# A change to a kernel

A Trainium2 kernel in raw Bass. Each change is traced through the code before it is run; then its result is given, and at the end why.

## The inputs

From the reference program:

~~~python
kernel_name = 'mk_adaln_d1_jaxref_r8_7c14a1'
~~~

The reference program's inputs, by name, type and shape:

~~~text
L0_attn_x: float32 [8, 512, 128]
L0_attn_A: float32 [64, 64]
L0_attn_Bw: float32 [64, 128]
L0_attn_Bb: float32 [64]
L0_attn_Cw: float32 [128, 64]
L0_attn_Cb: float32 [128]
L0_attn_Dw: float32 [128, 128]
L0_attn_Db: float32 [128]
L0_attn_W_ih: float32 [384, 128]
L0_attn_b_ih: float32 [384]
L0_attn_W_hh: float32 [384, 128]
L0_attn_b_hh: float32 [384]
L0_attn_proj_w: float32 [128, 128]
L0_attn_proj_b: float32 [128]
L0_attn_gate_w: float32 [2, 128]
L0_attn_gate_b: float32 [2]
L0_ffn_gate_w: float32 [8, 128]
L0_ffn_w1: float32 [8, 128, 512]
L0_ffn_b1: float32 [8, 512]
L0_ffn_w2: float32 [8, 512, 128]
L0_ffn_b2: float32 [8, 128]
L0_c: float32 [8, 128]
L0_wmod: float32 [128, 768]
~~~

## The kernel

This version passes the check below. Parts that the changes do not touch are left out, as marked.

~~~python
import concourse.bass as bass
from concourse import mybir
from contextlib import ExitStack
F32 = mybir.dt.float32
BF16 = mybir.dt.bfloat16
I32 = mybir.dt.int32
U32 = mybir.dt.uint32
ALU = mybir.AluOpType
ACT = mybir.ActivationFunctionType
AX = mybir.AxisListType
P = 128
B = 8
T = 16
NT = 32
SSM = 64
E = 8
FC = 4
EPS = 1e-5
BANK = 512
COLS = 64
S_WIDE = 128
KB = 3
W_HH, W_IH, W_B, W_DG = 0, 3 * P, 6 * P, 7 * P
W_PROJ = W_DG + P + 2
W_ROUTE = W_PROJ + P
W_MOD = W_ROUTE + E
W_ALL = W_MOD + 6 * P
BI_ALL = 2 * P + 2
CB_N, CB_IH, CB_HH = 0, 2, 5
CB_ALL = 8
C_ID, C_SCORE = 0, P
C_ALL = C_SCORE + E
Y_S, Y_G, Y_R = 0, P, P + 2
SEED_STEPS = 5
WG_R, WG_Z, WG_N, WG_M = 0, P, 2 * P, 3 * P
WG_PARTS = 4
BIAS_STEPS = 9
SIZE = [6, 7, 7, 6, 5]
NG = len(SIZE)
FIRST = [sum(SIZE[:k]) for k in range(NG)]
GMAX = max(SIZE)
SMAX = GMAX + E - 1
SLOT0 = [sum(SIZE[:k]) + k * (E - 1) for k in range(NG + 1)]
NSLOT = SLOT0[NG]
ORDER = [("slot", n) for n in range(SLOT0[NG - 1])]
for i in range(SIZE[-1] + E - 1):
    ORDER.append(("slot", SLOT0[NG - 1] + i))
    if i % 4 == 3 and i // 4 < 2:
        ORDER.append(("expert", i // 4))
ORDER += [("expert", e) for e in range(sum(what == "expert" for what, _ in ORDER), E)]
SLOT_OF = {i: n for i, (what, n) in enumerate(ORDER) if what == "slot"}
EXPERT_OF = {i: n for i, (what, n) in enumerate(ORDER) if what == "expert"}
DISPATCH_STEPS = 10
PLACE_STEPS = 5
ROUTE_STEPS = 6
BLOCKS = -(-(E * GMAX + E - 1) // FC) * FC
NBUF = 7
ND = 4
RING = 12
NO = 4
W_EXP = 2 * FC * P + FC + P
ENDED = (2, 2, 0, 0, 0, 0, 0, 0, 0, 1, 1, 0, 0, 0, 1, 0)
NEXT = (0, 0, 0, 0, 0, 0, 0, 1, 1, 0, 0, 1, 1, 1, 0, 0)
ROOM = 2
PICK = ("ABCXD", "BDCAX")
DVE_COST = (270, 215)
DVE_ROOM = (0, 0, 0, 215, 0, 270, 270, 0, 215, 0, 0, 0, 0, 270, 270, 215)
DVE_EARLY = {2: 15, 4: 15, 9: 23, 10: 23}
ACT_ROOM = (1, 1, 1, 1, 2, 1, 2, 1, 1, 1, 2, 2, 1, 1, 2, 2)
def taken(u):
    return (ENDED[u % T] if u >= T else 0) + (NEXT[u % T] if u < (NT - 1) * T else 0)
def group_of_tile(j):
    return max(k for k in range(NG) if FIRST[k] <= j)
FIXED0 = SLOT0[NG - 1]
EXTRA0 = FIXED0 + E
def fixed_expert(n):
    return n - FIXED0 if FIXED0 <= n < EXTRA0 else None
def turn(n):
    return n if n < FIXED0 else n - E
def slot_of_turn(q):
    return q if q < FIXED0 else q + E
def group_of_slot(n):
    return max(k for k in range(NG) if SLOT0[k] <= n)
def last_tile(k):
    return FIRST[k] + SIZE[k] - 1
NS = FIRST[-1] + SIZE[-1]
def place_at(j, n):
    if n < 2:
        return (j + 2) * T - 1
    return (j + 2) * T + (n - 2 if j + 2 < NT else 0)
def dispatch_at(k, n):
    at = (last_tile(k) + 2) * T
    return at + (2 + n if at < NT * T else 13 + n // 2)
def scatter_at(j):
    return (j + 2) * T + (4 if j + 2 < NT else 0)
def rows_at(k):
    return dispatch_at(k, DISPATCH_STEPS - 1) + 1
def order_of_units(k):
    first, end = SLOT0[k], SLOT0[k + 1] if k < NG - 1 else len(ORDER)
    todo = [("X", first, 0)]
    for n in range(first, end):
        todo += [("A", n, 0), ("A", n, 1)]
        if n > first:
            todo += [("B", n - 1, 0), ("B", n - 1, 1)]
        if k == NG - 1 and n + 1 in SLOT_OF:
            todo += [("X", n + 1, 0)]
        todo += [("C", n, 0), ("C", n, 1)]
        if k < NG - 1 and n + 1 < end:
            todo += [("X", n + 1, 0)]
        todo += [("D", n, 0), ("D", n, 1)]
    return todo + [("B", end - 1, 0), ("B", end - 1, 1)]
def schedule():
    at, on_act, ready, act_ops, dve_used, relu_open = {}, set(), {}, {}, {}, set()
    def may(event, u, place):
        return event in ready and ready[event] <= (u, place)
    def ok(unit, u, place, first):
        kind, n, h = unit
        new = n == first
        if kind == "X":
            return new or may(("C", n - 1, 0), u, place)
        if kind == "A":
            return may(("X", n, 0), u, place) and (new or (may(("C", n - 1, h), u, place) and ("D", n - 1, h) in ready))
        if kind == "C":
            return may(("A", n, h), u, place) and ("A", n, 1) in ready and (new or ("B", n - 1, h) in ready)
        if kind == "D":
            return may(("A", n, h), u, place) and (new or may(("B", n - 1, 1), u, place))
        return may(("C", n, h), u, place) and ("D", n, 1) in ready
    def dve_room(u):
        return 270 if u // T < DVE_EARLY.get(u % T, 0) else DVE_ROOM[u % T]
    def home(unit, u, place):
        kind, n, h = unit
        if kind == "D" or unit[0::2] == ("B", 0):
            return "PE"
        if (kind == "B" or kind != "X" and h) and dve_used.get(u, 0) + DVE_COST[kind == "B"] <= dve_room(u):
            return "DVE"
        if kind != "B" and act_ops.get(u + (place > 0), 0) < ACT_ROOM[(u + (place > 0)) % T]:
            return "ACT"
        return None
    u = 0
    for k in range(NG - 1):
        first, end = SLOT0[k], SLOT0[k + 1]
        head = {"X": [], "A": [], "B": [], "C": [], "D": []}
        for unit in order_of_units(k):
            head[unit[0]].append(unit)
        u = max(rows_at(k) + 4, u)
        while any(head.values()) and u < NT * T:
            place = 0
            while place < ROOM - taken(u):
                for kind in PICK[place > 0]:
                    unit = head[kind][0] if head[kind] else None
                    where = home(unit, u, place) if unit and ok(unit, u, place, first) else None
                    if where:
                        break
                else:
                    break
                head[kind].pop(0)
                at.setdefault(u, []).append(unit)
                ready[unit] = (u, place + 1)
                if where == "ACT":
                    act_ops[u + (place > 0)] = act_ops.get(u + (place > 0), 0) + 1
                    ready[unit] = (u + (place > 0) + 1, 0)
                    if unit[2]:
                        on_act.add(unit)
                if where == "DVE":
                    dve_used[u] = dve_used.get(u, 0) + DVE_COST[kind == "B"]
                    ready[unit] = (u + 1, 1)
                if kind in "AC" and unit[2]:
                    relu_open.update(range(u, ready[unit][0] + ready[unit][1]))
                place += 1
            u += 1
    def room(u):
        return 3 if u < NT * T + T else 2
    u, used = NT * T, 0
    for k in range(NG):
        if k < NG - 1 and rows_at(k) + 4 > u:
            u, used = rows_at(k) + 4, 0
        for i, what in enumerate(order_of_units(k)):
            if what in ready:
                continue
            if i == 1:
                u, used = u + 1, 0
            while used >= room(u):
                u, used = u + 1, 0
            at.setdefault(u, []).append(what)
            used += 1
            if k < NG - 1 and what[0] in "AC" and what[2]:
                on_act.add(what)
    return at, on_act, relu_open
def pre_steps():
    pre, rstd = {}, {}
    for j in range(1, NT):
        at = (j - 1) * T
        steps = (at + 2, at + 3, at + 4, at + 5) if j < 3 else (at - 7, at - 6, at, at + 1)
        for part, u in enumerate(steps):
            pre.setdefault(u, []).append((j, part))
        rstd.setdefault(steps[1], []).append(j)
    return pre, rstd
PRE_AT, RSTD_AT = pre_steps()
UNITS, ON_ACT, RELU_OPEN = schedule()
Y_STEP = {SLOT_OF[i]: u for u, what in UNITS.items() for kind, i, second in what
          if kind == "B" and second and i in SLOT_OF}
Y_AT = {u: n for n, u in Y_STEP.items()}
def final_steps():
    gather, final, u, f = {}, {}, 0, 0
    for k in range(NG):
        done = Y_STEP[SLOT0[k + 1] - 1]
        for i in range(SIZE[k]):
            u = max(u + 1, done + 4)
            if u < NT * T:
                u += min((14 - u) % T, (5 - u) % T if k >= 2 else T)
            if u >= NT * T:
                u = max(u, gather[FIRST[k] + i - 1] + (9 if k < NG - 1 else 3), NT * T + 13)
            gather[FIRST[k] + i] = u
            f = max(f + 1, u + (4 if u < NT * T else 12), NT * T + 18 if u + 4 >= NT * T else 0)
            final[FIRST[k] + i] = f
    return gather, final
GATHER_AT, FINAL_AT = final_steps()
OUT_AT = {j: u + (0 if u + 2 > NT * T else 2 if u % T == 2 else 1) for j, u in FINAL_AT.items()}
TAIL = NT * T + 1
TAIL_X = TAIL + 1
X_STEP = {SLOT_OF[i]: u for u, what in UNITS.items() for kind, i, second in what if kind == "X"}
U_END = max(max(FINAL_AT.values()), max(UNITS)) + 4
def adaln_kernel(nc, x, silu_in, weights, ssm_weights, w1, b1, w2, b2, col_bias, bias_a, bias_b,
                 bias_const, const, out):
    ctx = ExitStack()
    with ctx:
        def sb(name, shape, dt=F32):
            return ctx.enter_context(nc.sbuf_tensor(name, shape, dt))
        def bank(name):
            return ctx.enter_context(nc.psum_tensor(name, [P, 512], F32))
        def sem(name):
            return ctx.enter_context(nc.semaphore(name))
        x_sb = sb("x_sb", [P, NT * P])
        w_sb = sb("w_sb", [P, W_ALL])
        ws_sb = sb("ws_sb", [P, 2 * P])
        w_all = sb("w_all", [P, E, W_EXP])
        wx = sb("wx", [P, NBUF, W_EXP])
        wx1, wx2 = wx[:, :, 0:FC * P], wx[:, :, FC * P:2 * FC * P]
# ... lines 239 to 299 left out
        before = sb("before", [P, P], BF16)
# ... lines 301 to 319 left out
        expert = sb("expert", [P, NG, SMAX], I32)
# ... lines 321 to 330 left out
        gate = sb("gate", [P, E])
        acc = sb("acc", [P, P])
        nz_bank = [bank("nz_bank0"), bank("nz_bank1")]
        rs_bank = [bank("rs_bank0"), bank("rs_bank1")]
        hid_bank = [bank("hid_bank_a"), bank("hid_bank_b")]
        y_bank = bank("y_bank")
        work = bank("work")
        rows = [nc.dram_tensor(f"rows{g}", (BLOCKS * P, P), F32) for g in range(3)]
# ... lines 339 to 352 left out
        r_seeded, n_seeded, z_seeded, s_seeded, seed_step = (
            sem("r_seeded"), sem("n_seeded"), sem("z_seeded"), sem("s_seeded"), sem("seed_step"))
        pre_n_ready, hs_ready, tanh_ready, h_ready = (
            sem("pre_n_ready"), sem("hs_ready"), sem("tanh_ready"), sem("h_ready"))
        ve1_done, ve2_done, rs1_ready, rs2_ready = sem("ve1_done"), sem("ve2_done"), sem("rs1_ready"), sem("rs2_ready")
        ln1_step, h1_ready = sem("ln1_step"), sem("h1_ready")
# ... lines 359 to 362 left out
        h2_ready, h2T_filled, h2T_ready = sem("h2_ready"), sem("h2T_filled"), sem("h2T_ready")
        logits_filled, lmax_done, ld_ready, sp_ready = (
            sem("logits_filled"), sem("lmax_done"), sem("ld_ready"), sem("sp_ready"))
        route_step, prob_done, onehot_ready = sem("route_step"), sem("prob_done"), sem("onehot_ready")
        iota_set, tables_set = sem("iota_set"), sem("tables_set")
# ... lines 368 to 375 left out
        w1a_ready, w1b_ready, relu_a_ready, relu_b_ready = (
            sem("w1a_ready"), sem("w1b_ready"), sem("relu_a_ready"), sem("relu_b_ready"))
        gate_ready, acc_step = sem("gate_ready"), sem("acc_step")
        w2_done, y_ready, fin_step, o_ready, stored = (
            sem("w2_done"), sem("y_ready"), sem("fin_step"), sem("o_ready"),
            [sem(f"stored{b}") for b in range(NO)])
        def ge(eng, s, n):
            if n > 0:
                eng.wait_ge(s, n)
        def exists(tile):
            return 0 <= tile < NT
        def steps(step):
            for u in range(U_END):
                step(u, u // T, u // T % 2, u % T)
        def below(n, b, m):
            return len(range(b, n, m)) if n > b else 0
        def r_cols(q, t, width=B):
            return rs_bank[q][:, t * B:t * B + width]
        def s_cols(g, width=B):
            return rs_bank[g // T % 2][0:SSM, P + g % T * B:P + g % T * B + width]
        def n_pairs(q, t, width=B):
            return nz_bank[q][:, 2 * t * B:2 * (t * B + width)].rearrange("p (b k) -> p b k", k=2)
        def z_cols(q, t, width=B):
            return nz_bank[1 - q][:, 2 * P + t * B:2 * P + t * B + width]
        def blocks(k):
            return rows[k % 3].ap().rearrange("(s p) d -> p s d", p=P)
        def rows_bank(n):
            return hid_bank[0][:, P:2 * P] if X_STEP[n] < TAIL_X else rs_bank[0][:, 0:P]
        def bias1(i, chunk):
            if i in EXPERT_OF:
                return w_all[:, EXPERT_OF[i], 2 * FC * P + chunk:2 * FC * P + chunk + 1]
            n = SLOT_OF[i]
            if fixed_expert(n) is not None:
                return w_all[:, fixed_expert(n), 2 * FC * P + chunk:2 * FC * P + chunk + 1]
            return bx1[:, turn(n) % NBUF, chunk:chunk + 1]
        def dense_y(e):
            return (nz_bank[0], nz_bank[1], rs_bank[0], rs_bank[1])[e % ND][:, 0:P]
        mod_sa, mod_ca, mod_ga, mod_sb, mod_cb, mod_gb = (mod[:, k * P:(k + 1) * P] for k in range(6))
        ident = const_sb[:, C_ID:C_ID + P]
        ones_tok = ones_bf[:, :]
        block = ctx.enter_context(nc.Block())
        @block.sync
        def _(eng):
            eng.dma_start(ct_sb[:, :], silu_in[:, :]).then_inc(c_loaded, 16)
            eng.dma_start(x_sb[:, 0:2 * P], x[:, 0:2 * P]).then_inc(x0_loaded, 16)
            eng.dma_start(cb_sb[:, :], col_bias[:, :]).then_inc(s_loaded, 16)
            eng.dma_start(const_sb[:, :], const[:, :]).then_inc(s_loaded, 16)
            eng.dma_start(w_sb[:, 0:W_MOD], weights[:, 0:W_MOD]).then_inc(w_loaded, 16)
            eng.wait_ge(ws_cleared, 1)
            eng.dma_start(ws_sb[0:SSM, 0:SSM], ssm_weights[:, 0:SSM]).then_inc(w_loaded, 16)
            eng.dma_start(ws_sb[0:SSM, P:2 * P], ssm_weights[:, SSM:SSM + P]).then_inc(w_loaded, 16)
            eng.dma_start(ba_sb[:, :], bias_a[:, :]).then_inc(bias_loaded, 16)
            eng.dma_start(bb_sb[:, :], bias_b[:, :]).then_inc(bias_loaded, 16)
            eng.dma_start(bc_sb[:, :], bias_const[:, :]).then_inc(bias_loaded, 16)
            eng.dma_start(x_sb[:, 2 * P:], x[:, 2 * P:]).then_inc(x_loaded, 16)
# ... lines 431 to 434 left out
            def zero_rows(g):
                eng.dma_start(rows[g].ap().rearrange("(p s r) d -> p s (r d)", p=P, r=FC),
                              zeros[:, :].unsqueeze(1).to_broadcast([P, BLOCKS // FC, BANK])
                              ).then_inc(rows_zeroed[g], 16)
            zero_rows(0)
            block_of = {}
            def load_expert(n):
                k, q = group_of_slot(n), turn(n)
                b, s = q % NBUF, q - SLOT0[k]
                if q >= NBUF:
                    ge(eng, y_ready, slot_of_turn(q - NBUF) + 1)
                eng.wait_ge(dispatch, DISPATCH_STEPS * (k + 1))
                if n == 0:
                    eng.wait_ge(w_all_loaded, 64)
                e = eng.value_load(expert[0:1, k, s:s + 1], min_val=0, max_val=E - 1)
                eng.dma_start(wx[:, b:b + 1, :], w_all[:, bass.ds(e, 1), :]).then_inc(wx_loaded[b], 16)
                if s == 0 and k < NG - 1:
                    eng.wait_ge(scattered[k % 3], 16 * sum(SIZE[i] for i in range(k % 3, k + 1, 3)))
                at = block_of[n] = eng.value_load(place[0:1, k, s:s + 1], min_val=0, max_val=BLOCKS - 1)
                if n >= EXTRA0:
# ... lines 455 to 458 left out
            def load_fixed(n):
                k = NG - 1
                if n == FIXED0:
                    eng.wait_ge(scattered[k % 3], 16 * sum(SIZE[i] for i in range(k % 3, k + 1, 3)))
                at = fixed_expert(n) * GMAX
                eng.dma_start(xs_last[:, n - FIXED0:n - FIXED0 + 1, :],
                              blocks(k)[:, at:at + 1, :]).then_inc(last_loaded[n - FIXED0], 16)
            def store_y(n):
                k, b = group_of_slot(n), n % NBUF
                ge(eng, y_ready, n + 1)
                at = block_of.pop(n) if fixed_expert(n) is None else fixed_expert(n) * GMAX
                eng.dma_start(blocks(k)[:, bass.ds(at, 1), :], y_sb[:, b:b + 1, :]).then_inc(y_stored[b], 16)
            load_at = {}
            for n in range(NSLOT):
                if fixed_expert(n) is not None:
                    continue
                at, q = rows_at(group_of_slot(n)), turn(n)
                if q >= NBUF:
                    at = max(at, Y_STEP[slot_of_turn(q - NBUF)] + 1)
                load_at.setdefault(at, []).append(n)
            def step(u, c, q, t):
# ... lines 480 to 497 left out
        def _(eng):
# ... lines 499 to 510 left out
            def rstd(j, mv, ve, rs, step, ve_done, ready):
                ge(eng, step, 3 * j + 2)
                ge(eng, ready, j)
                nc.gpsimd.tensor_tensor(ve[:, :], mv[:, 1:2], eps[:, :], ALU.add).then_inc(ve_done, 1)
                ge(eng, ve_done, j + 1)
                nc.gpsimd.tensor_tensor(rs[:, :], ve[:, :], half[:, :], ALU.pow).then_inc(ready, 1)
            def index(tensor, j):
                return bass.IndirectOffsetOnAxis(ap=tensor[:, j:j + 1], axis=0)
            def scatter(j):
                k = group_of_tile(j)
                if j == FIRST[k]:
                    eng.wait_ge(rows_zeroed[k % 3], 16)
                    if k >= 3:
                        for b in range(4):
                            ge(eng, yg_loaded[b], 16 * below(FIRST[k - 2], b, 4))
                eng.wait_ge(placed, PLACE_STEPS * (j + 1))
                nc.gpsimd.indirect_dma_start(rows[k % 3].ap(), index(pos, j),
                                             h2_ring[:, j % RING, :], None).then_inc(scattered[k % 3], 16)
            def gather(j):
                k = group_of_tile(j)
                for b in range(NBUF):
                    ge(eng, y_stored[b], 16 * below(SLOT0[k + 1], b, NBUF))
                ge(eng, o_ready, j - 3)
                nc.gpsimd.indirect_dma_start(yg[:, j % 4, :], None,
                                             rows[k % 3].ap(), index(pos, j)).then_inc(yg_loaded[j % 4], 16)
            rstd(0, mv1, ve1, rs1, ln1_step, ve1_done, rs1_ready)
            eng.wait_ge(w_loaded, 48)
# ... lines 538 to 542 left out
            def step(u, c, q, t):
                for tile in RSTD_AT.get(u, []):
                    rstd(tile, mv1, ve1, rs1, ln1_step, ve1_done, rs1_ready)
                if t == 7 and exists(c - 1):
                    rstd(c - 1, mv2, ve2, rs2, ln2_step, ve2_done, rs2_ready)
                for j in range(NS):
                    if u == scatter_at(j):
                        ge(eng, h_ready, min(u, NT * T))
                        scatter(j)
                    if u == GATHER_AT[j]:
                        ge(eng, h_ready, min(u, NT * T))
                        gather(j)
            steps(step)
        @block.scalar
        def _(eng):
            eng.dma_start(w_sb[:, W_MOD:], weights[:, W_MOD:]).then_inc(m_loaded, 16)
            eng.wait_ge(zeros_set, 1)
            def clear(ring, first, end, width):
                nc.scalar.copy(ring[:, 1, first:end, :], zeros[:, 0:width].unsqueeze(1).to_broadcast(
                    [P, end - first, width])).then_inc(ring_cleared, 1)
            eng.wait_ge(c_loaded, 16)
            nc.scalar.activation(ct_sig[:, :], ct_sb[:, :], ACT.Silu).then_inc(ct_done, 1)
            clear(s_ring, 0, 8, S_WIDE)
            def pre_transposed(j, q):
                ge(eng, h1T_filled, j + 1)
                nc.scalar.copy(h1T[:, q, :], work[:, 0:P]).then_inc(h1T_ready, 1)
            def seed_r(q):
                nc.scalar.copy(r_cols(q, 0, P), r_seed[:, :]).then_inc(r_seeded, 1)
            def seed_s(q):
                nc.scalar.copy(rs_bank[q][:, P:2 * P], s_seed[:, :]).then_inc(s_seeded, 1)
            def seed_nh(q):
                nc.scalar.copy(n_pairs(q, 0, P)[:, :, 0], n_seed[:, :]).then_inc(n_seeded, 1)
            def copy_ni(j, q):
                ge(eng, in_filled, j + 1)
                nc.scalar.activation(n_pairs(q, 0, P)[:, :, 1], work[:, 0:P], ACT.Identity,
                                     bias=n_bias[:, 0:1]).then_inc(n_seeded, 1)
            def copy_z(j, q):
                ge(eng, iz_filled, j + 1)
                nc.scalar.activation(z_cols(q, 0, P), (work if j else y_bank)[:, 0:P], ACT.Identity,
                                     bias=gate_bias[:, 1:2]).then_inc(z_seeded, 1)
            def exponentials(j):
                ge(eng, ld_ready, j + 1)
                ge(eng, prob_done, j)
                nc.scalar.activation(sp[:, :], ld[:, :], ACT.Tanh, scale=0.5).then_inc(sp_ready, 1)
            def leaves_by_act(kind, i, second):
                return kind in "XAC" and (not second or (kind, i, second) in ON_ACT)
# ... lines 589 to 602 left out
            def step(g, c, q, t):
# ... lines 604 to 629 left out
                if exists(j):
# ... lines 631 to 634 left out
                    if t == 9:
                        ge(eng, h2T_filled, j + 1)
                        nc.scalar.copy(h2T[:, 1 - q, :], work[:, 0:P]).then_inc(h2T_ready, 1)
                    if t == 12:
                        exponentials(j)
# ... lines 640 to 661 left out
            def store_out(j):
                ge(eng, o_ready, j + 1)
                eng.dma_start(out[:, j * P:(j + 1) * P], o_sb[:, j % NO, :]).then_inc(stored[j % NO], 16)
# ... lines 665 to 671 left out
            eng.wait_ge(mod_filled, 2)
            nc.scalar.copy(mod[:, 3 * P:6 * P], nz_bank[1][:, 0:3 * P]).then_inc(mod_copied, 1)
            copy_ni(0, 0)
            ge(eng, mod_copied, 1)
# ... lines 676 to 679 left out
        def _(eng):
# ... lines 681 to 701 left out
            def pre(j, part):
                if part == 3:
                    ge(eng, h1T_filled, j)
                layer_norm(j, st1, mv1, rs1, xc1, mod_ca, mod_sa, h1[:, :], ln1_step, rs1_ready, h1_ready, part)
            def post(j, part):
                if part == 3 and j >= RING:
                    k = group_of_tile(j - RING)
                    ge(eng, scattered[k % 3], 16 * sum(SIZE[i] for i in range(k % 3, k + 1, 3)))
                layer_norm(j, st2, mv2, rs2, xc2, mod_cb, mod_sb, h2_ring[:, j % RING, :], ln2_step, rs2_ready, h2_ready,
                           part)
# ... lines 712 to 727 left out
            eng.wait_ge(mod_filled, 1)
            nc.vector.tensor_scalar(mod_ca, nz_bank[0][:, P:2 * P], 1.0, None, ALU.add).then_inc(mod_taken, 1)
            nc.vector.tensor_copy(mod_sa, nz_bank[0][:, 0:P]).then_inc(mod_taken, 1)
            eng.wait_ge(mod_taken, 1)
            pre(0, 2)
            nc.vector.tensor_copy(mod_ga, nz_bank[0][:, 2 * P:3 * P]).then_inc(mod_taken, 1)
            eng.wait_ge(mod_taken, 2)
            pre(0, 3)
# ... lines 736 to 742 left out
            def modulation(n):
# ... lines 744 to 748 left out
                if n == 2:
                    nc.vector.scalar_tensor_tensor(out=ma, in0=gates, scalar=-1.0, in1=gates,
                                                   op0=ALU.mult, op1=ALU.max).then_inc(mod_step, 1)
                if n == 3:
                    eng.wait_ge(mod_step, 3)
                    nc.vector.tensor_scalar(ma, ma, 0.25, None, ALU.max).then_inc(mod_step, 1)
                if n == 4:
                    eng.wait_ge(mod_step, 4)
# ... lines 757 to 776 left out
            def route(j, jq, t):
                if t == 10:
                    ge(eng, logits_filled, j + 1)
                    nc.vector.reduce_max(lmax[:, :], work[:, 0:E], AX.X).then_inc(lmax_done, 1)
                if t == 11:
                    ge(eng, lmax_done, j + 1)
                    nc.vector.tensor_scalar(ld[:, :], work[:, 0:E], lmax[:, 0:1], None,
                                            ALU.subtract).then_inc(ld_ready, 1)
                    ge(eng, ld_ready, j + 1)
                    nc.vector.scalar_tensor_tensor(out=score[:, :], in0=ld[:, :], scalar=0.0,
# ... lines 787 to 808 left out
            def tables(n):
                if n == 0:
                    eng.wait_ge(iota_set, 3)
                    nc.vector.tensor_scalar(before[:, :], order_i[:, :], 0.0, None, ALU.is_gt).then_inc(tables_set, 1)
                if n == 1:
                    nc.vector.tensor_copy(count[:, :], count_i[:, :]).then_inc(tables_set, 1)
                    nc.vector.tensor_copy(block_row[:, :, :].rearrange("p e i -> p (e i)"),
                                          block_i[:, :]).then_inc(tables_set, 1)
                if n == 2:
                    eng.wait_ge(tables_set, 4)
            def place_rows(j, n):
                done = PLACE_STEPS * j
                before_j = block_row[:, :, 0] if j in FIRST else next_row[:, j - 1, :]
                if n == 0:
                    ge(eng, rank_filled, j + 1)
                    ge(eng, placed, done)
                    nc.vector.tensor_tensor(row[:, :], before_j, work[:, 0:E], ALU.add).then_inc(placed, 1)
                if n == 1:
                    nc.vector.tensor_tensor(next_row[:, j, :], before_j, work[:, P:P + E], ALU.add).then_inc(placed, 1)
                if n == 2:
                    ge(eng, placed, done + 2)
# ... lines 830 to 870 left out
            def step(g, c, q, t):
# ... lines 872 to 882 left out
                if exists(c):
# ... lines 884 to 891 left out
                    nc.vector.scalar_tensor_tensor(out=h_ring[:, q, t, :], in0=mw[:, k, :], scalar=-0.5,
                                                   in1=u[:, k, :], op0=ALU.mult, op1=ALU.add).then_inc(h_ready, 1)
                j = c - 1
                if exists(j):
# ... lines 896 to 900 left out
                    if t == 3:
                        ge(eng, yr_ready, j + 1)
                        nc.vector.scalar_tensor_tensor(out=mix[:, :], in0=work[:, Y_S:Y_S + P],
                                                       scalar=g_sb[:, 0:1], in1=yr_sb[:, :],
                                                       op0=ALU.mult, op1=ALU.add).then_inc(mix_ready, 1)
# ... lines 906 to 921 left out
                if c == NT and t == 13:
                    ge(eng, prob_done, NT)
                    ge(eng, onehot_ready, NT)
                    nc.vector.tensor_scalar(gate[:, :], onehot[:, NT - 1, :], prob[:, NT - 1:NT], None,
                                            ALU.mult).then_inc(gate_ready, 1)
                if c == NT + 1 and t < E:
                    b2_e = w_all[:, t, 2 * FC * P + FC:W_EXP]
                    ge(eng, gate_ready, 1)
                    ge(eng, acc_step, t)
                    if t == 0:
                        nc.vector.tensor_scalar(acc[:, :], b2_e, gate[:, 0:1], None, ALU.mult).then_inc(acc_step, 1)
                    else:
                        nc.vector.scalar_tensor_tensor(out=acc[:, :], in0=b2_e, scalar=gate[:, t:t + 1],
                                                       in1=acc[:, :], op0=ALU.mult, op1=ALU.add).then_inc(acc_step, 1)
                if c == 0 and t < BIAS_STEPS:
                    bias_part(t)
                if c == 0 and BIAS_STEPS <= t < BIAS_STEPS + 5:
                    modulation(t - BIAS_STEPS)
                if c == 1 and t < 3:
                    tables(t)
                for i in range(NS):
                    for n in range(PLACE_STEPS):
                        if g == place_at(i, n):
                            place_rows(i, n)
                for i in range(NG):
                    for n in range(DISPATCH_STEPS):
                        if g == dispatch_at(i, n):
                            lay_out(i, n)
                for tile, part in PRE_AT.get(g, []):
                    pre(tile, part)
                for kind, i, second in UNITS.get(g, []):
                    if second and kind in "AC" and (kind, i, second) not in ON_ACT:
                        h = kind == "C"
                        ge(eng, w1b_ready, 2 * i + h + 1)
                        nc.vector.tensor_scalar(hid_b[:, h, :], hid_bank[1][:, 0:P], bias1(i, 2 * h + 1), 0.0,
                                                ALU.add, ALU.max).then_inc(relu_b_ready, 1)
                    if second and kind == "B" and i in EXPERT_OF:
                        e = EXPERT_OF[i]
                        ge(eng, w2_done, 2 * i + 2)
                        ge(eng, acc_step, E + e)
                        nc.vector.scalar_tensor_tensor(out=acc[:, :], in0=dense_y(e), scalar=gate[:, e:e + 1],
                                                       in1=acc[:, :], op0=ALU.mult, op1=ALU.add).then_inc(acc_step, 1)
                    if second and kind == "B" and i in SLOT_OF:
                        n = SLOT_OF[i]
                        ge(eng, w2_done, 2 * i + 2)
                        ge(eng, y_stored[n % NBUF], 16 * (n // NBUF))
                        b2_n = (bx2[:, turn(n) % NBUF, :] if fixed_expert(n) is None
                                else w_all[:, fixed_expert(n), 2 * FC * P + FC:W_EXP])
                        nc.vector.tensor_tensor(y_sb[:, n % NBUF, :], y_bank[:, 0:P], b2_n,
                                                ALU.add).then_inc(y_ready, 1)
                for j in range(NS):
                    if g == FINAL_AT[j]:
                        eng.wait_ge(yg_loaded[j % 4], 16 * (j // 4 + 1))
                        ge(eng, o_ready, j)
                        nc.vector.scalar_tensor_tensor(out=fin_g[:, :], in0=yg[:, j % 4, :], scalar=prob[:, j:j + 1],
                                                       in1=mod_gb, op0=ALU.mult, op1=ALU.mult).then_inc(fin_step, 1)
                    if g == OUT_AT[j]:
                        ge(eng, fin_step, j + 1)
                        ge(eng, stored[j % NO], 16 * (j // NO))
                        nc.vector.tensor_tensor(o_sb[:, j % NO, :], fin_g[:, :], x_sb[:, j * P:(j + 1) * P],
                                                ALU.add).then_inc(o_ready, 1)
            steps(step)
            j = NT - 1
            ge(eng, acc_step, 2 * E)
            ge(eng, o_ready, j)
            nc.vector.tensor_tensor(fin_g[:, :], acc[:, :], mod_gb, ALU.mult).then_inc(fin_step, 1)
            ge(eng, fin_step, j + 1)
            ge(eng, stored[j % NO], 16 * (j // NO))
            nc.vector.tensor_tensor(o_sb[:, j % NO, :], fin_g[:, :], x_sb[:, j * P:(j + 1) * P],
                                    ALU.add).then_inc(o_ready, 1)
        @block.tensor
        def _(eng):
            def mm(out, weights, moving, start, stop, skip_group_check=False):
                for c in range(0, weights.shape[1], COLS):
                    last = nc.tensor.matmul(out[c:c + COLS], weights[:, c:c + COLS], moving, start=start, stop=stop,
                                            skip_group_check=skip_group_check)
                return last
            def transpose(out, tile):
                return mm(out, tile, ident, start=True, stop=True)
            def fill(filled):
                mm(filled, zeros[:, 0:P], zeros[:, 0:filled.shape[1]], start=True, stop=True).then_inc(bank_filled, 1)
            eng.wait_ge(zeros_set, 1)
            fill(nz_bank[0][:, 0:3 * P])
            fill(nz_bank[1][:, 0:3 * P])
            fill(rs_bank[0][:, 0:2 * P])
            fill(rs_bank[1][:, 0:2 * P])
            eng.wait_ge(ct_ready, 1)
            eng.wait_ge(m_loaded, 16)
            for k in range(2):
                mm(nz_bank[k][:, 0:3 * P], ct_tok[:, :], w_sb[:, W_MOD + k * 3 * P:W_MOD + (k + 1) * 3 * P],
                   start=False, stop=True, skip_group_check=True).then_inc(mod_filled, 1)
            def pre(j, q, part):
                if part == 0:
                    ge(eng, h1_ready, j + 1)
                    transpose(work[:, 0:P], h1[:, :]).then_inc(h1T_filled, 1)
                if part == 1:
                    ge(eng, h1T_ready, j + 1)
                    mm(work[:, 0:P], w_sb[:, W_IH + 2 * P:W_IH + 3 * P], h1T[:, q, :],
                       start=True, stop=True).then_inc(in_filled, 1)
                if part == 2:
# ... lines 1022 to 1025 left out
                if part == 3:
                    if j > 0:
                        ge(eng, n_seeded, 2 * j + 2)
                    mm((work if j else y_bank)[:, 0:P], w_sb[:, W_IH + P:W_IH + 2 * P], h1T[:, q, :],
                       start=True, stop=True).then_inc(iz_filled, 1)
                if part == 4:
                    mm(rs_bank[q][0:SSM, P:2 * P], w_sb[:, W_B:W_B + SSM], h1T[:, q, :],
                       start=False, stop=True, skip_group_check=True)
            eng.wait_ge(s_loaded, 32)
# ... lines 1035 to 1039 left out
            def state_space(g, pq, pt):
                return mm(s_cols(g, S_WIDE), ws_sb[:, 0:SSM], s_ring[:, pq, pt, :],
                          start=False, stop=True, skip_group_check=True)
            def carried(g):
                q, t = g // T % 2, g % T
                if g == 1:
                    eng.wait_ge(wg_scaled, WG_PARTS)
                ge(eng, uw_ready, 2 * g - 1)
                mm(r_cols(q, t), wg[:, WG_M:WG_M + P], mw[:, (g - 1) % 2, :], start=False, stop=True, skip_group_check=True)
            def count_of(kinds, u, place):
                return sum(kind in kinds and second
                           for at, what in UNITS.items() if at <= u
                           for i, (kind, n, second) in enumerate(what) if at < u or i < place)
            def hold_clock(u, place, width):
                ge(eng, relu_b_ready, count_of("AC", u, place))
                mm(hid_bank[1][:, 0:width], ident, w_sb[:, W_MOD:W_MOD + width], start=True, stop=True)
            def unit(kind, i, second):
                h = kind in "CB"
                at = (2 * h + second) * P
                dense = i in EXPERT_OF
                e, n = EXPERT_OF.get(i), SLOT_OF.get(i)
                fixed = None if dense else fixed_expert(n)
                b = None if dense or fixed is not None else turn(n) % NBUF
                whole = dense or fixed is not None
                e = e if dense else fixed
                if kind == "X":
                    if n < FIXED0:
                        eng.wait_ge(xs_loaded[b], 16 * (n // NBUF + 1))
                    else:
                        eng.wait_ge(last_loaded[n - FIXED0], 16)
                    if X_STEP[n] < TAIL_X:
                        ge(eng, relu_a_ready, 2 * i)
                    else:
                        ge(eng, h_ready, NT * T)
                    transpose(rows_bank(n), xs_sb[:, b, :] if n < FIXED0 else xs_last[:, n - FIXED0, :]).then_inc(x_filled, 1)
                    return
                if kind in "AC":
                    if kind == "A" and not second:
                        if dense:
                            ge(eng, h2T_ready, NT)
                        else:
                            if b is not None:
                                eng.wait_ge(wx_loaded[b], 16 * (turn(n) // NBUF + 1))
                            ge(eng, xT_ready, n + 1)
                    ge(eng, (relu_a_ready, relu_b_ready)[second], 2 * i + h)
                    mm(hid_bank[second][:, 0:P], w_all[:, e, at:at + P] if whole else wx1[:, b, at:at + P],
                       h2T[:, (NT - 1) % 2, :] if dense else xT[:, n % 2, :],
                       start=True, stop=True).then_inc((w1a_ready, w1b_ready)[second], 1)
                    return
                if kind == "D" and not second:
                    if not dense:
                        ge(eng, y_ready, n)
                    elif e == 0:
                        ge(eng, hs_ready, NT * T)
                        ge(eng, h_ready, NT * T)
                    elif e >= ND:
                        ge(eng, acc_step, E + e - ND + 1)
                ge(eng, (relu_a_ready, relu_b_ready)[second], 2 * i + h + 1)
                last = mm(dense_y(e) if dense else y_bank[:, 0:P], (hid_a, hid_b)[second][:, h, :],
                          w_all[:, e, FC * P + at:FC * P + at + P] if whole else wx2[:, b, at:at + P],
                          start=kind == "D" and not second, stop=kind == "B" and second > 0)
                if second:
                    last.then_inc(w2_done, 1)
            def repeated(columns):
                return columns.unsqueeze(1).to_broadcast([P, P // E, E])
            def tile_work(c, q, t, g):
                j = c - 1
                if exists(j):
                    jq = 1 - q
                    if t == 0:
                        ge(eng, ld_ready, j)
                        ge(eng, placed, PLACE_STEPS * (j - 1) + 2)
                        mm(work[:, 0:2 * P + 2], ones_tok, bias_bf[:, :],
                           start=True, stop=False)
                        mm(work[:, 0:P + 2], h1T[:, jq, :], w_sb[:, W_DG:W_DG + P + 2], start=False, stop=False)
                    if t == 1:
                        ge(eng, h_ready, c * T)
                        mm(work[:, Y_R:Y_R + P], h_ring[:, jq, :, :].rearrange("p t b -> p (t b)"), w_sb[:, W_PROJ:W_PROJ + P],
                           start=False, stop=False)
                        ge(eng, s_hist_ready, c)
                        mm(work[:, Y_S:Y_S + P], s_hist[:, :], ws_sb[:, P:2 * P],
                           start=False, stop=True).then_inc(y_filled, 1)
                    if t == 9:
                        ge(eng, h2_ready, j + 1)
                        if exists(c + 1):
                            ge(eng, n_seeded, 2 * c + 4)
                        transpose(work[:, 0:P], h2_ring[:, j % RING, :]).then_inc(h2T_filled, 1)
                    if t == 10:
                        ge(eng, h2T_ready, j + 1)
                        mm(work[:, 0:P], h2T[:, jq, :], repeated(w_sb[:, W_ROUTE:W_ROUTE + E]),
                           start=True, stop=True).then_inc(logits_filled, 1)
                    if t == 14:
                        ge(eng, onehot_ready, c)
                        if exists(c + 1):
                            ge(eng, z_seeded, c + 2)
                        if c == 1:
                            eng.wait_ge(tables_set, 4)
                        mm(work[:, 0:P], before[:, :], repeated(onehot[:, j, :]),
                           start=True, stop=True, skip_group_check=True)
                        mm(work[:, P:2 * P], ones_bf[:, :], repeated(onehot[:, j, :]),
                           start=False, stop=True, skip_group_check=True).then_inc(rank_filled, 1)
                if exists(c + 1):
                    if t == 7:
                        ge(eng, mix_ready, c)
                        pre(c + 1, 1 - q, 0)
                    if t == 8:
                        pre(c + 1, 1 - q, 1)
                    if t == 11:
                        pre(c + 1, 1 - q, 2)
                    if t == 12:
                        pre(c + 1, 1 - q, 4)
                    if t == 13:
                        ge(eng, ld_ready, c)
                        pre(c + 1, 1 - q, 3)
            def step(g, c, q, t):
# ... lines 1155 to 1159 left out
                if exists(c):
                    k = (t - 1) % 2
                    ge(eng, uw_ready, 2 * g)
                    mm(r_cols(q, t), wg[:, WG_R:WG_R + P] if g else w_sb[:, W_HH:W_HH + P], u[:, k, :],
                       start=False, stop=True, skip_group_check=True).then_inc(r_ready, 1)
                    ge(eng, h_ready, g)
                    if g == 0:
                        ge(eng, n_seeded, 2)
                    if t == 14 and exists(c + 1):
                        ge(eng, z_seeded, c + 2)
                    mm(n_pairs(q, t), wg[:, WG_N:WG_N + P] if g else w_sb[:, W_HH + 2 * P:W_HH + 3 * P],
                       h_ring[:, pq, pt, :].unsqueeze(2).to_broadcast([P, B, 2]),
                       start=False, stop=True, skip_group_check=True).then_inc(rn_ready, 1)
                    if g == 0:
                        ge(eng, z_seeded, 1)
                    if t == 2 and exists(c + 1):
                        ge(eng, n_seeded, 2 * c + 3)
                    if t == 9 and exists(c + 1):
                        ge(eng, n_seeded, 2 * c + 4)
                    mm(z_cols(q, t), wg[:, WG_Z:WG_Z + P] if g else w_sb[:, W_HH + P:W_HH + 2 * P], h_ring[:, pq, pt, :],
                       start=False, stop=True, skip_group_check=True).then_inc(z_ready, 1)
                if t != 9:
                    tile_work(c, q, t, g)
                units = UNITS.get(g, [])
                for kind, n, second in units:
                    unit(kind, n, second)
                if t == 9:
                    tile_work(c, q, t, g)
                if exists(c):
                    room = 0 if g in RELU_OPEN else ROOM - taken(g) - len(units)
                    if room == 2:
                        hold_clock(g, len(units), 2 * P)
                    if room == 1:
                        hold_clock(g, len(units), P)
                    if g == 0:
                        ge(eng, rn_ready, 2)
                    ge(eng, hs_ready, g)
                    state_space(g, pq, pt).then_inc(s_ready, 1)
                    if exists((g + 1) // T):
                        carried(g + 1)
            steps(step)
def kernel(**inputs):
    import numpy as np
    import concourse.bacc as bacc
    from concourse.bass_utils import run_bass_kernel_spmd
    a = {k.removeprefix("L0_"): np.asarray(v) for k, v in inputs.items()}
    f32 = np.float32
    def zeros(*shape):
        return np.zeros(shape, f32)
# ... lines 1209 to 1221 left out
    def rows(*parts):
        return np.tile(np.concatenate(parts), (KB, 1))
# ... lines 1224 to 1229 left out
    arrays = dict(x=x, silu_in=a["c"].T, weights=weights, ssm_weights=ssm_weights, w1=w1, b1=b1, w2=w2, b2=np.tile(a["ffn_b2"].reshape(-1), (P, 1)),
# ... lines 1231 to 1233 left out
    for name, array in arrays.items():
        array = np.ascontiguousarray(array)
        feeds[f"in_{name}"] = array
        args.append(nc.dram_tensor(f"in_{name}", array.shape, mybir.dt.from_np(array.dtype),
                                   kind="ExternalInput").ap())
    args.append(nc.dram_tensor("out_0", (P, NT * P), F32, kind="ExternalOutput").ap())
# ... lines 1240 to 1244 left out
~~~

## The check

Each version is built for the chip and then run in the instruction-level simulator with its race detector on. The run must end, and the outputs must be finite and agree with the reference within bounds. A version can fail by a data race, a semaphore race, a deadlock, NaN or inf, wrong values, a read of memory that it has not written, or a refusal by the build. The simulator fills memory that was never written with NaN and refuses most reads of bytes that still belong to an earlier tile. The race detector takes semaphore waits and drains, with what follows from them, as order. Queue order serves between TensorE's matmuls and transposes, except in the row-tile case below; on another engine it does not order a compute instruction's write after an earlier compute instruction's read, whatever the distance. It also counts as data races, when nothing orders them, two engines on one PSUM bank and 32-partition quadrant, reads included; two matmuls from different row tiles of one tiling mode into one bank and quadrant; and two Pool instructions in which different Q7 cores both read or both write the same 16 partitions, the cores being counted from each operand's start partition. A wait on an engine's compute instruction covers its earlier compute instructions. Most reads of SBUF or PSUM bytes last written under another tensor's name are refused, padding included.

## Change 1, to the kernel above

~~~diff
--- before.py
+++ after.py
@@ -35,18 +35,19 @@
 WG_R, WG_Z, WG_N, WG_M = 0, P, 2 * P, 3 * P
 WG_PARTS = 4
 BIAS_STEPS = 9
-SIZE = [6, 7, 7, 6, 5]
+SIZE = [6, 6, 6, 6, 7]
+DENSE_FIRST = 2
 NG = len(SIZE)
 FIRST = [sum(SIZE[:k]) for k in range(NG)]
 GMAX = max(SIZE)
 SMAX = GMAX + E - 1
 SLOT0 = [sum(SIZE[:k]) + k * (E - 1) for k in range(NG + 1)]
 NSLOT = SLOT0[NG]
-ORDER = [("slot", n) for n in range(SLOT0[NG - 1])]
+ORDER = [("slot", n) for n in range(SLOT0[NG - 1])] + [("expert", e) for e in range(DENSE_FIRST)]
 for i in range(SIZE[-1] + E - 1):
     ORDER.append(("slot", SLOT0[NG - 1] + i))
-    if i % 4 == 3 and i // 4 < 2:
-        ORDER.append(("expert", i // 4))
+    if i % 5 == 4 and i // 5 < 2:
+        ORDER.append(("expert", DENSE_FIRST + i // 5))
 ORDER += [("expert", e) for e in range(sum(what == "expert" for what, _ in ORDER), E)]
 SLOT_OF = {i: n for i, (what, n) in enumerate(ORDER) if what == "slot"}
 EXPERT_OF = {i: n for i, (what, n) in enumerate(ORDER) if what == "expert"}
@@ -81,6 +82,7 @@
     return q if q < FIXED0 else q + E
 def group_of_slot(n):
     return max(k for k in range(NG) if SLOT0[k] <= n)
+DENSE_AT = NT * T + 10
 def last_tile(k):
     return FIRST[k] + SIZE[k] - 1
 NS = FIRST[-1] + SIZE[-1]
@@ -97,7 +99,7 @@
     return dispatch_at(k, DISPATCH_STEPS - 1) + 1
 def order_of_units(k):
     first, end = SLOT0[k], SLOT0[k + 1] if k < NG - 1 else len(ORDER)
-    todo = [("X", first, 0)]
+    todo = [("X", first, 0)] if first in SLOT_OF else []
     for n in range(first, end):
         todo += [("A", n, 0), ("A", n, 1)]
         if n > first:
@@ -174,10 +176,12 @@
     for k in range(NG):
         if k < NG - 1 and rows_at(k) + 4 > u:
             u, used = rows_at(k) + 4, 0
+        if k == NG - 1 and DENSE_AT > u:
+            u, used = DENSE_AT, 0
         for i, what in enumerate(order_of_units(k)):
             if what in ready:
                 continue
-            if i == 1:
+            if i == 1 and what[1] in SLOT_OF:
                 u, used = u + 1, 0
             while used >= room(u):
                 u, used = u + 1, 0
~~~

### Trace

1. The diff, hunk by hunk.
 - Constants: `SIZE` becomes [6, 6, 6, 6, 7] and `DENSE_FIRST = 2` is new. `ORDER` puts experts 0 and 1 before the last group's slots, and experts 2 and 3 after its fifth and tenth slots. This touches `SLOT0`, `FIRST`, `SLOT_OF`, `EXPERT_OF`, and every index in slots and rows.
 - `DENSE_AT = NT * T + 10` = 522.
 - `order_of_units`: the leading X is emitted only if the first index is a slot.
 - `schedule()`: the last group starts no earlier than 522, and the step skipped after a leading X is kept only for slots. This moves `dense_y` banks, `acc_step`, `w2_done` and `rs_bank[0]` uses in time.

2. Index tables. `FIRST` = 0, 6, 12, 18, 24; `SLOT0` = 0, 13, 26, 39, 52, 66. `GMAX` stays 7 and `SMAX` stays 14, so `expert`, `place` and `BLOCKS` keep their sizes. `NS` is 31 as before, so tile 31 is still the dense tile. `FIXED0` = 52 and `EXTRA0` = 60. `ORDER` indices 52 and 53 are experts 0 and 1, 54 to 58 are slots 52 to 56, 59 is expert 2, 60 is slot 57, and 61 is slot 58. Each index is used once, so no shape or range problem appears here.

3. Does the X chain still have one X per slot in the last group? Index 52 gives A, A, C, C, D, D with no X, because 53 is an expert. Index 53 gives A, A, B(52), then X(54), since 54 is in `SLOT_OF`. Every later slot gets its X from its predecessor. The counts `x_filled` and `xT_ready` go by slot, and the relu counts go by index i, which stays sequential. This closes.

4. Are the inputs of the first dense units present? A(52,0) waits `ge(eng, h2T_ready, NT)`. The transpose of tile 31 runs at g = 32·16 + 9 = 521 and its copy on the scalar engine follows, so 522 is the next step. D(52,0) waits `hs_ready` and `h_ready` at 512 before writing `nz_bank[0]`. Expert 1 follows it on the same queue into `nz_bank[1]`. The PE side can start at 522.

5. When does B(52,1) fall? If the earlier groups have ended by 522, then u = 522 with room 3. Step 522 takes A(52,0), A(52,1), C(52,0); 523 takes C(52,1), D, D; 524 takes A(53,0), A(53,1), B(52,0); 525 takes B(52,1). The condition `if i == 1 and what[1] in SLOT_OF` adds no gap for index 52.

6. What does the Vector queue do at g = 525 for this unit? The printed lines are `ge(eng, w2_done, 2 * i + 2)` and `ge(eng, acc_step, E + e)`, here `acc_step` >= 8 for e = 0. Who raises `acc_step` to 8? The `acc` chain sits under `if c == NT + 1 and t < E`, so g = 528 to 535, one increment per step, on the same Vector engine. `gate` itself is made at g = 525, earlier in that step. The other increments of `acc_step` come from the dense B units, each behind its own wait. At g = 525 `acc_step` is 0, and the instructions that would raise it stand behind the wait in the same in-order queue. The Vector engine would stop there for ever.

7. Could leftovers of groups 0 to 3 push the dense units late enough? B(52,1) must land at g >= 535. After 528 the room is 2, and this is the tenth unit of the group, so the group would have to begin near 531. From 512 to 527 there is room for 48 units and three more steps take 6, so over 50 units would have to be left over.
 Group starts `rows_at(k) + 4`: last tiles 5, 11, 17, 23 give 128, 224, 320, 416, each 96 steps apart. A slot costs nine units, so a group has 13 · 9 = 117. `taken` removes 7 + 5 = 12 of 32 places per 16 steps, so 96 steps offer about 120. The capacity thus nearly matches the work. `DVE_ROOM` has seven usable steps per tile late on, and `ACT_ROOM` sums to 21, against about 2.2 slots per tile. A leftover above 50 units is therefore not expected, although the exact greedy result is not worked out by hand.

8. How far would the other engines go? Index 54 is slot 52: its D waits `y_ready` >= 52, the slots before the dense ones, which can be met. Index 55 is slot 53: its D waits `y_ready` >= 53, and that needs the Vector addition of slot 52, which lies behind the stalled wait. The PE would stop there, before index 59. Stores and gathers that need later `y_ready` counts would stop as well. Nothing outside the Vector engine increments `acc_step`.

9. Remaining place: expert 2 at index 59. `dense_y(2)` is `rs_bank[0][:, 0:P]`, and `rows_bank` for `X_STEP` >= 514 is the same columns. PE order: X(60), C(59), D(59,0), D(59,1), A(60), B(59,0), B(59,1), X(61). Does X(61) wait for the Vector read of `dense_y(2)`? It waits only `last_loaded` and `h_ready` 512, while that read waits `w2_done` >= 120 and has `acc_step` behind it. Nothing orders the two. D(59,0) likewise waits `relu_a_ready` and not `xT_ready`, so the copy out of X(60) is open too (its reader is in left-out lines). The Trainium skill's PSUM page has TensorE writing a bank × quadrant while VectorE reads it as a collision. In the passing code the interleaved experts were 0 and 1, in the nz banks, so this overlap is new.

10. Weighing. Two faults stand. The wait at g = 525 on `acc_step` >= 8 comes first and does not depend on timing, as long as the earlier groups end before about 531; the stalled Vector queue keeps the PE from reaching index 59. Should the leftovers be larger than estimated, the `rs_bank[0]` overlap of expert 2 would remain as a race. The forecast is a hang on the Vector engine.

Verdict before the run: it deadlocks (chance of passing: 3 in 100).

### Result

The version deadlocked.

~~~text
DeadlockException: Deadlock detected!
simulate(): machine quiescent with 39 timeline(s) still parked — deadlock:
  core 0 I-14772: parked on SemWait { wait: SyncWait { sync_type: semaphore, id: 224, ant_name: Some("acc_step"), wait_mode: sem_ge_imm, wait_value: Some(8), wait_reg: None }, receive_overhead_ns: 7 }
  core 0 I-1888: parked on SemWait { wait: SyncWait { sync_type: semaphore, id: 171, ant_name: Some("dispatch"), wait_mode: sem_ge_imm, wait_value: Some(50), wait_reg: None }, receive_overhead_ns: 0 }
  core 0 I-25050: parked on SemWait { wait: SyncWait { sync_type: semaphore, id: 222, ant_name: Some("relu_b_ready"), wait_mode: sem_ge_imm, wait_value: Some(108), wait_reg: None }, receive_overhead_ns: 29 }
  core 0 I-2884: parked on SemWait { wait: SyncWait { sync_type: semaphore, id: 228, ant_name: Some("o_ready"), wait_mode: sem_ge_imm, wait_value: Some(19), wait_reg: None }, receive_overhead_ns: 8 }
[cut]
~~~

## Trying a fix

Step 6 found it: `acc_step` >= 8 is expert 0's wait, ahead of its raisers. `relu_b_ready` >= 108 fits A(54,1), earlier than step 8's stop; `dispatch` >= 50 needs later Vector steps. The bias sums must follow `gate`. Step 9's `rs_bank[0]` clash is mended too. The message is cut.

~~~diff
--- before.py
+++ after.py
@@ -57,5 +57,5 @@
 BLOCKS = -(-(E * GMAX + E - 1) // FC) * FC
 NBUF = 7
-ND = 4
+ND = 3
 RING = 12
 NO = 4
@@ -414,5 +414,5 @@
             return bx1[:, turn(n) % NBUF, chunk:chunk + 1]
         def dense_y(e):
-            return (nz_bank[0], nz_bank[1], rs_bank[0], rs_bank[1])[e % ND][:, 0:P]
+            return (nz_bank[0], nz_bank[1], rs_bank[1])[e % ND][:, 0:P]
         mod_sa, mod_ca, mod_ga, mod_sb, mod_cb, mod_gb = (mod[:, k * P:(k + 1) * P] for k in range(6))
         ident = const_sb[:, C_ID:C_ID + P]
@@ -929,12 +929,12 @@
                     nc.vector.tensor_scalar(gate[:, :], onehot[:, NT - 1, :], prob[:, NT - 1:NT], None,
                                             ALU.mult).then_inc(gate_ready, 1)
-                if c == NT + 1 and t < E:
-                    b2_e = w_all[:, t, 2 * FC * P + FC:W_EXP]
+                for e in range(E if c == NT and t == 13 else 0):
+                    b2_e = w_all[:, e, 2 * FC * P + FC:W_EXP]
                     ge(eng, gate_ready, 1)
-                    ge(eng, acc_step, t)
-                    if t == 0:
+                    ge(eng, acc_step, e)
+                    if e == 0:
                         nc.vector.tensor_scalar(acc[:, :], b2_e, gate[:, 0:1], None, ALU.mult).then_inc(acc_step, 1)
                     else:
-                        nc.vector.scalar_tensor_tensor(out=acc[:, :], in0=b2_e, scalar=gate[:, t:t + 1],
+                        nc.vector.scalar_tensor_tensor(out=acc[:, :], in0=b2_e, scalar=gate[:, e:e + 1],
                                                        in1=acc[:, :], op0=ALU.mult, op1=ALU.add).then_inc(acc_step, 1)
                 if c == 0 and t < BIAS_STEPS:
~~~

All eight bias sums now precede B(52,1) in the Vector queue, since `gate` is made at 525 and that unit falls there at the earliest. Three dense banks leave `rs_bank[0]` to the row transposes; experts from 3 on wait for the read of the expert three earlier, which both queues place before them. The new risk is a left-out use of `ND`, or a race later in the tail that the hang hid. Chance of passing: 83 in 100.

The patched version passed the check.

The run confirms that the wait on `acc_step` is met and the tail ends; the version was not run on a chip. The patch cures the fault with its waits kept. It gives up the spread of the bias sums over eight steps and one of four dense banks, so from expert 3 on a dense unit waits for an earlier read. No run showed the `rs_bank[0]` clash or tested its mend alone. That later Vector steps raise `dispatch` is a guess at left-out lines.

## Why change 1 failed

The rule comes from the code and the Trainium skill's PSUM page: VectorE's queue is strict FIFO, so an instruction that waits for a count cannot stand ahead, in that queue, of an instruction whose increment the count needs. A chip would hang as well. The old kernel has the same wait. Its passing shows that the schedule placed expert 0's addition after the bias sums, a greedy result not worked out by hand.

The trace in hindsight. Step 6 decided it. Step 8 is false in "The PE would stop there", at index 55's `y_ready` wait: A(54,1) needs `relu_b_ready` at 2 * 54 and comes earlier in the PE order. Step 7 is false in "`ACT_ROOM` sums to 21": the entries sum to 22. Its leftover estimate was a guess, and the result settles it: the dense units were early enough. Step 9's second fault was not shown by a run, and rested partly on a left-out reader. The patched version does not have it, since `dense_y` no longer uses `rs_bank[0]`.

To carry over. When a schedule change moves work earlier on an in-order engine, take each wait on a semaphore that the same engine raises and check that the increments which its count needs from that engine are issued before it.
